# A change to a kernel

A Trainium2 kernel in raw Bass. Each change is traced through the code before it is run; then its result is given, and at the end why.

## The inputs

The reference program's inputs, by name, type and shape:

~~~text
x: float32 [8, 512, 512]
ctx_1024: float32 [8, 512, 512]
L0_xattn_Wq: float32 [512, 512]
L0_xattn_bq: float32 [512]
L0_xattn_Wk: float32 [512, 512]
L0_xattn_bk: float32 [512]
L0_xattn_Wv: float32 [512, 512]
L0_xattn_bv: float32 [512]
L0_xattn_Wo: float32 [512, 512]
L0_xattn_bo: float32 [512]
L0_ffn_U1: float32 [512, 128]
L0_ffn_V1: float32 [128, 2048]
L0_ffn_b1: float32 [2048]
L0_ffn_U2: float32 [2048, 128]
L0_ffn_V2: float32 [128, 512]
L0_ffn_b2: float32 [512]
~~~

## The kernel

This version passes the check below. Parts that the changes do not touch are left out, as marked.

~~~python
import concourse.bass as bass
from concourse import mybir
from contextlib import ExitStack
FP32 = mybir.dt.float32
F32R = mybir.dt.float32r
BF16 = mybir.dt.bfloat16
ALU = mybir.AluOpType
ACT = mybir.ActivationFunctionType
AXIS_X = mybir.AxisListType.X
B, S, D = 8, 512, 512
P = 128
H, HD = 16, 32
NT = S // P
NK = D // P
HG = P // HD
NG = H // HG
# ... lines 17 to 21 left out
UNITS = 10
A_UNITS, B_UNITS = HG, HG
TERMS = ((0, 0), (0, 1), (1, 0))
def wait_apart(eng, met, count, sem, value):
    if not isinstance(value, int):
        value = eng.to_reg(value)
    eng.wait_ge(met, count)
    eng.wait_ge(sem, value)
def attention_phase(nc, x, ctx_in, Wq, bq, Wk, bk, Wv, bv, Wo, bo, x1_dram):
    with ExitStack() as ctx:
        def sb(name, shape, dt=FP32):
            return ctx.enter_context(nc.sbuf_tensor(name, shape, dt))
        def sem(name):
            return ctx.enter_context(nc.semaphore(name))
        wqT = sb("wqT", [P, 2, NK, D], F32R)
        wkT = sb("wkT", [P, 2, NK, D], F32R)
        wvT = sb("wvT", [P, 2, NK, D], F32R)
        woT = sb("woT", [P, 2, NK, D], F32R)
        xnT = sb("xnT", [P, 2, NK, S], F32R)
        cxT = sb("cxT", [P, 2, NK, S], F32R)
        attnT = sb("attnT", [P, 2, NK, S], F32R)
        QLO, QHI, KHI, KLO = range(4)
# ... lines 44 to 53 stand in the diff
        negmax = sb("negmax", [P, NT, HG])
        bo_all = sb("bo_all", [P, D])
        ident = sb("ident", [P, P])
        ident16 = sb("ident16", [P, P], BF16)
        mask16 = sb("mask16", [P, P], BF16)
        ones32 = sb("ones32", [P, HD])
        ones_row = sb("ones_row", [1, P])
        bqc = sb("bqc", [P, NK])
        bkc = sb("bkc", [P, NK])
        bvc = sb("bvc", [P, NK])
# ... lines 64 to 75 left out
        stack_made = sem("stack_made")
        w_ready = sem("w_ready")
# ... lines 78 to 81 left out
        x_loaded = sem("x_loaded")
        ctx_loaded = sem("ctx_loaded")
        gen_ready = sem("gen_ready")
        rounded = sem("rounded")
        evacuated = sem("evacuated")
# ... lines 87 to 94 left out
        av0_done = sem("av0_done")
        av_done = sem("av_done")
        recip_done = sem("recip_done")
        attn_scaled = sem("attn_scaled")
        attn_rounded = sem("attn_rounded")
        attn_ready = sem("attn_ready")
        stats_done = sem("stats_done")
        mv_done = sem("mv_done")
        var_done = sem("var_done")
        rstd_done = sem("rstd_done")
# ... lines 105 to 137 stand in the diff
            if kind == "first":
                return width(AHEAD)
            sofar = width(AHEAD) + width(in_step("first"))
            if kind == "tail":
                return sofar + (B - 2) * width(in_step("mid")) + width(in_step("last"))
            return b * width(in_step("mid")) + (sofar - width(in_step("mid")))
# ... lines 144 to 148 left out
        def use(b, kind, key):
            return before(b, kind, len) + uses_of(kind).index(key)
        def split(b, kind, key):
            l = uses_of(kind)
# ... lines 153 to 164 stand in the diff
                return "A", u
            if u < A_UNITS + B_UNITS:
                return "B", u - A_UNITS
# ... lines 168 to 186 stand in the diff
                    for row, pair in enumerate((slice(QHI, KHI + 1), slice(QLO, KHI + 1, 2), slice(QHI, KLO + 1, 2))):
                        sp.dma_start(qs[row * HD:(row + 1) * HD, slot, :, h, :].bitcast(FP32),
                                     qk[rows, pair, :].bitcast(FP32)).then_inc(stacked, 16)
            def stack_max(slot):
                for half in range(2):
                    sp.dma_start(qs[M_ROW + half:M_ROW + half + 1, slot, 0, :, :].bitcast(FP32),
                                 mrow[half * HG:(half + 1) * HG, :].bitcast(FP32)).then_inc(m_stacked, 16)
            def store_x1(b, at, kind):
                for t in range(NT):
                    sp.wait_ge(evacuated, use(at, kind, ("o", t)) + 1)
# ... lines 197 to 204 stand in the diff
                sp.dma_start(c[:, :], b_.rearrange("(m p) -> p m", p=P), allow_slow_non_contiguous=True).then_inc(small_loaded, 16)
            sp.dma_start(attn[0:1, :], bo.rearrange("(a n) -> a n", a=1)).then_inc(bo_loaded, 16)
            sp.wait_ge(w_ready, NK)
            load_weight(3, Wo)
            sp.wait_ge(stack_made, 4)
            for n in (0, 1):
                sp.wait_ge(evacuated, use(None, "ahead", ("k", n - 2)) + 1)
# ... lines 212 to 227 stand in the diff
                        stack(g % 2, range(1))
                    if looks_ahead(kind, g):
                        sp.wait_ge(evacuated, use(b, kind, ("m", g)) + 1)
                        stack_max((g + 1) % 2)
                    if projects(kind, g):
                        stack(g % 2, range(1, HG))
# ... lines 234 to 240 stand in the diff
        @block.gpsimd
        def _(pool):
            pool.memset(ident[:, :], 0.0).then_inc(const_step, 1)
            pool.wait_ge(const_step, 1)
            pool.affine_select(out=ident[:, :], in_=ident[:, :], compare_op=ALU.not_equal, fill=1.0,
# ... lines 246 to 251 left out
            pool.affine_select(out=mask16[:, :], in_=mask16[:, :], compare_op=ALU.is_ge, fill=MASKED,
# ... lines 253 to 255 left out
            def rstds(done):
                wait_apart(pool, const_step, 2, mv_done, done * NT + NT)
                pool.tensor_scalar(varp[:, :], mv[:, :, 1], EPS, None, ALU.add).then_inc(var_done, 1)
# ... lines 259 to 261 left out
            for slot in range(2):
                pool.memset(qs[M_ROW:P, slot, :, :, :].bitcast(FP32), 0.0).then_inc(stack_made, 1)
            pool.wait_ge(stack_made, 2)
            for slot in range(2):
                pool.memset(qs[M_ROW:M_ROW + 2, slot, 1, :, :].bitcast(FP32), 1.0).then_inc(stack_made, 1)
            pool.wait_ge(stack_made, 4)
            rstds(0)
            def causal(view):
                pool.affine_select(out=view, in_=view, compare_op=ALU.is_ge, fill=0.0, base=0,
# ... lines 271 to 277 stand in the diff
                    wait_apart(pool, const_step, 7, exp_done, units + A_UNITS)
                    causal(pa[:, :, 0:P])
                    wait_apart(pool, const_step, 7, exp_done, units + A_UNITS + B_UNITS)
                    causal(pb[:, :, 0:P])
                    causal(pb[:, :, K_HI:S])
                    wait_apart(pool, const_step, 7, exp_done, units + UNITS)
                    causal(pc4[:, :, 0:P])
                    pool.wait_ge(av0_done, grp + 1)
                    pool.wait_ge(masked, grp * 4 + 4)
                    pool.tensor_tensor(pa[:, :, K_LO:S], pa[:, :, K_LO:S], pb[:, :, 0:S - K_LO], ALU.add).then_inc(folded, 1)
                    pool.wait_ge(folded, grp * 3 + 1)
                    pool.tensor_tensor(pa[:, :, K_MID:S], pa[:, :, K_MID:S], pc4, ALU.add).then_inc(folded, 1)
                    pool.wait_ge(folded, grp * 3 + 2)
                    pool.tensor_tensor(pa[:, :, K_HI:S], pa[:, :, K_HI:S], pb[:, :, K_HI:S], ALU.add).then_inc(folded, 1)
                    if g == 1 and kind != "last":
                        rstds(b + 1)
                    if g >= 2:
                        pool.wait_ge(x_loaded, b * 32 + (32 if kind == "last" else 48))
                        pool.wait_ge(evacuated, use(None, "ahead", ("bo",)) + 1)
                        for t in range((g - 2) * 2, (g - 1) * 2):
                            pool.tensor_tensor(xbuf[:, t, :], xbuf[:, t, :], bo_all[:, :], ALU.add).then_inc(residual_ready, 1)
            steps(pool, step)
        @block.scalar
        def _(act):
            def gen(kind, key):
                ps = bank(kind, key)
                return ps[:, :].rearrange("p (k t) -> p k t", k=NK) if key[0] in "cx" else ps[:, :]
            def hi(out, b, kind, key, bias=None):
                act.wait_ge(gen_ready, use(b, kind, key) + 1)
                if bias is None:
                    nc.scalar.activation(out, gen(kind, key), ACT.Copy).then_inc(rounded, 1)
                else:
                    nc.scalar.activation(out, gen(kind, key), ACT.Identity, bias=bias).then_inc(rounded, 1)
            def weight_hi(i):
                for k in range(NK):
                    n = i * NK + k
                    act.wait_ge(w_ready, n + 1)
                    nc.scalar.activation(WEIGHTS[i][0][:, 0, k, :], weight_ps[n % 6][:, :], ACT.Copy).then_inc(w_rounded, 1)
            def token_hi(b, kind, name, t):
                hi((cxT if name == "c" else xnT)[:, 0, :, t * P:(t + 1) * P], b, kind, (name, t))
            def attn_hi(grp, g):
                act.wait_ge(attn_scaled, grp + 1)
                nc.scalar.activation(attnT[:, 0, g, :], attn[:, :], ACT.Identity, bias=bvc[:, g:g + 1]).then_inc(attn_rounded, 1)
            weight_hi(0)
            for name in "cx":
                for t in range(NT):
                    token_hi(None, "ahead", name, t)
            weight_hi(1)
            act.wait_ge(small_loaded, 48)
            for g in (-2, -1):
                if g == -1:
                    act.wait_ge(stacked, 16 * STACK_DMAS)
# ... lines 330 to 336 stand in the diff
                    mt = (g + 2) % NG
                    for u in range(UNITS):
                        act.wait_ge(score_ready, units + u + 1)
                        nc.scalar.activation(probs[:, u, :], score_ps[u % 2][:, :], ACT.Exp, scale=SCALE).then_inc(exp_done, 1)
                        if u == 8 and not (kind == "first" and g == 0):
                            attn_hi(grp - 1, (g - 1) % NG)
                        if g == 2 and kind != "last" and u in X_AT:
                            token_hi(b, kind, "x", X_AT.index(u))
                    if projects(kind, g):
                        act.wait_ge(stacked, (grp + 2) * (16 * STACK_DMAS))
                        halves = [(QHI, "q", bqc), (KHI, "k", bkc)]
                        for half, name, bias in halves[::-1] if g == 2 else halves:
                            hi(qk[:, half, :], b, kind, (name, g), bias[:, mt:mt + 1])
                    if g == 1 and kind != "last":
                        for t in range(NT):
                            token_hi(b, kind, "c", t)
# ... lines 353 to 355 left out
        def _(dve):
            def gen(kind, key):
                ps = bank(kind, key)
                return ps[:, :].rearrange("p (k t) -> p k t", k=NK) if key[0] in "cx" else ps[:, :]
            def lo(out, hi_half, b, kind, key, bias=None):
                dve.wait_ge(rounded, split(b, kind, key) + 1)
                hi_half = hi_half.bitcast(FP32)
                if bias is None:
                    nc.vector.tensor_tensor(out, gen(kind, key), hi_half, ALU.subtract).then_inc(evacuated, 1)
                else:
                    nc.vector.scalar_tensor_tensor(out, gen(kind, key), bias, hi_half, ALU.add, ALU.subtract).then_inc(evacuated, 1)
            def weight_lo(i):
                for k in range(NK):
                    n = i * NK + k
                    dve.wait_ge(w_rounded, n + 1)
                    nc.vector.tensor_tensor(WEIGHTS[i][0][:, 1, k, :], weight_ps[n % 6][:, :],
                                            WEIGHTS[i][0][:, 0, k, :].bitcast(FP32), ALU.subtract).then_inc(w_split, 1)
            def tile_stats(t):
                nc.vector.bn_stats(stats[:, t, :], xbuf[:, t, :]).then_inc(stats_done, 1)
# ... lines 375 to 383 left out
            def token_lo(b, kind, name, t):
                to, cols = cxT if name == "c" else xnT, slice(t * P, (t + 1) * P)
                lo(to[:, 1, :, cols], to[:, 0, :, cols], b, kind, (name, t))
            def maxima(n_units, u):
                dve.wait_ge(max_ready, n_units + u + 1)
                kind, j = unit(u)
                ps = max_ps[u % 2]
                def take(out, in_):
                    return nc.vector.tensor_reduce(out, in_, AXIS_X, ALU.max, negate=True)
                if kind == "A":
                    take(negmax[:, 3, j:j + 1], ps[:, :]).then_inc(max_done, 1)
                elif kind == "B":
                    take(negmax[:, 0, j:j + 1], ps[:, 0:P])
                    take(negmax[:, 2, j:j + 1], ps[:, P:S]).then_inc(max_done, 1)
                else:
                    take(negmax[:, 1, 2 * j:2 * j + 2], ps[:, :].rearrange("p (h k) -> p h k", h=2)).then_inc(max_done, 1)
            def split_maxima(n):
                dve.wait_ge(max_done, n * UNITS + UNITS)
# ... lines 402 to 405 left out
            def maxima_out(b, kind, g):
                dve.wait_ge(gen_ready, use(b, kind, ("m", g)) + 1)
                nc.vector.tensor_copy(mrow[:, :], bank(kind, ("m", g))[0:2 * HG, :]).then_inc(evacuated, 1)
            def attn_scale(b, kind, grp):
                if kind != "first" or grp:
                    if not (isinstance(grp, int) and grp == 0):
                        dve.wait_ge(attn_ready, grp)
                dve.wait_ge(av_done, grp + 1)
                nc.vector.reciprocal(attn[:, :], den_ps[:, :]).then_inc(recip_done, 1)
                dve.wait_ge(recip_done, grp + 1)
                nc.vector.tensor_tensor(attn[:, :], out_ps[:, :], attn[:, :], ALU.mult).then_inc(attn_scaled, 1)
            def attn_lo(grp, g):
# ... lines 418 to 432 stand in the diff
            mean_and_variance(0)
            weight_lo(0)
            dve.wait_ge(gen_ready, use(None, "ahead", ("bo",)) + 1)
            nc.vector.tensor_copy(bo_all[:, :], bank("ahead", ("bo",))[:, :]).then_inc(evacuated, 1)
            normalise(0)
            for name in "cx":
                for t in range(NT):
                    token_lo(None, "ahead", name, t)
            weight_lo(1)
            dve.wait_ge(small_loaded, 48)
            for g in (-2, -1):
# ... lines 444 to 466 stand in the diff
                        lo(qk[:, QLO, :], qk[:, QHI, :], b, kind, ("q", g), bqc[:, mt:mt + 1])
                    def k_lo():
# ... lines 469 to 479 stand in the diff
                                tile_stats(u // 2)
# ... lines 481 to 502 stand in the diff
                n = use(b, kind, key)
                if kind != "ahead" or n >= 2:
                    pe.wait_ge(evacuated, n - 1)
                return bank(kind, key)
            def transposed(ps, of):
# ... lines 508 to 528 stand in the diff
                    n = i * NK + k
# ... lines 530 to 550 stand in the diff
                kind, j = unit(u)
                ps = max_ps[u % 2]
                def scores(h, qt, c0, c1):
                    nc.tensor.matmul(ps[:, c0:c1], qs[0:M_ROW, slot, 0, h, qt * P:(qt + 1) * P],
                                     qs[0:M_ROW, slot, 1, h, 0:c1 - c0], start=True, stop=False)
                def mask(c):
                    return nc.tensor.matmul(ps[:, c:c + P], ident16[:, :], mask16[:, :], start=False, stop=True)
                if kind == "A":
                    scores(j, 3, 0, S)
                    done = mask(3 * P)
                elif kind == "B":
# ... lines 562 to 570 left out
            def score_unit(units, slot, u):
# ... lines 572 to 574 left out
                ps = score_ps[u % 2]
# ... lines 576 to 580 left out
                elif kind == "B":
                    scores(j, 3, 2 * P, 2 * P, S)
                    done = scores(j, 1, P, 0, 3 * P)
                else:
                    scores(2 * j, 2, 2 * P, 0, 2 * P)
                    done = scores(2 * j + 1, 2, 2 * P, 2 * P, S)
                done.then_inc(score_ready, 1)
            def maxima_across(b, kind, g, n):
                ps = claim(b, kind, ("m", g))
                pe.wait_ge(max_lo, n + 1)
                for t in range(NT):
# ... lines 592 to 601 stand in the diff
            weight(0)
            pe.wait_ge(bo_loaded, 16)
            pe.wait_ge(const_step, 7)
            nc.tensor.matmul(claim(None, "ahead", ("bo",))[:, :], ones_row[:, :], attn[0:1, :],
# ... lines 606 to 708 stand in the diff
            return ctx.enter_context(nc.sbuf_tensor(name, shape, dt))
        def sem(name):
            return ctx.enter_context(nc.semaphore(name))
# ... lines 712 to 715 left out
        u1 = sb("u1", [P, 2, NK, R], F32R)
        v1 = sb("v1", [P, 2, FF], F32R)
        u2 = sb("u2", [P, 2, NF, R], F32R)
        v2 = sb("v2", [P, 2, D], F32R)
# ... lines 720 to 731 left out
        xnT = sb("xn2T", [P, 2, NK, S], F32R)
# ... lines 733 to 747 left out
        x_loaded = sem("f_x_loaded")
        w_rounded = sem("f_w_rounded")
        w_split = sem("f_w_split")
        gen_ready = sem("f_gen_ready")
        rounded = sem("f_rounded")
        evacuated = sem("f_evacuated")
# ... lines 754 to 771 left out
        def use(j, last, key):
            if j is None:
                return FIRST.index(key)
            return j * len(STEP) + (len(FIRST) + (LAST if last else STEP).index(key))
        def bank(j, last, key):
            l = FIRST if j is None else LAST if last else STEP
            return gen_ps[l.index(key) % GENS]
# ... lines 779 to 783 left out
        def _(sp):
            def load(j):
                sp.dma_start(xa[:, :, :], x1_dram[bass.ds(j, 1), :, :].rearrange("a (t p) d -> p (a t) d", p=P)).then_inc(x_loaded, 16)
            load(0)
            sp.dma_start(u1_raw[:, :, :], U1.rearrange("(k p) r -> p k r", p=P)).then_inc(w_loaded[0], 16)
# ... lines 789 to 793 left out
            def step(j, last):
                if not last:
                    sp.wait_ge(y_ready, j * NT + NT)
                    load(j + 1)
                for t in range(NT):
                    sp.wait_ge(evacuated, use(j, last, ("o", t)) + 1)
                    sp.dma_start(out[bass.ds(j, 1), t * P:(t + 1) * P, :].rearrange("a p d -> (a p) d"),
                                 y[:, t, :]).then_inc(stored, 16)
# ... lines 802 to 806 left out
        def _(pool):
# ... lines 808 to 819 left out
            def step(j, last):
                pool.wait_ge(x_loaded, j * 16 + 16)
                pool.wait_ge(normed, j * NT + NT)
                pool.wait_ge(evacuated, 1)
                if not (isinstance(j, int) and j == 0):
                    pool.wait_ge(stored, j * (16 * NT))
                for t in range(NT):
                    pool.tensor_tensor(y[:, t, :], xa[:, t, :], b2_all[:, :], ALU.add).then_inc(y_ready, 1)
                if not last:
                    rstds(j + 1)
# ... lines 830 to 834 left out
        def _(act):
# ... lines 836 to 854 left out
            def step(j, last):
                tiles = j * NF
                for m in range(NF + 1):
                    if m < NF:
                        act.wait_ge(h_ready, tiles + m + 1)
                        if not (isinstance(j, int) and j == 0 and m < RING):
                            act.wait_ge(h_split, tiles + m + 1 - RING)
                        nc.scalar.activation(gelu[:, m % RING, :], h_ps[m % BANKS][:, :], ACT.Gelu_apprx_tanh,
                                             bias=b1c[:, m:m + 1]).then_inc(gelu_done, 1)
                    if m >= 1:
                        n = m - 1
                        act.wait_ge(gelu_done, tiles + n + 1)
                        if not (isinstance(j, int) and j == 0 and n < RING):
                            act.wait_ge(h_used, tiles + n + 1 - RING)
                        nc.scalar.activation(hT[:, n % RING, 0, :], gelu[:, n % RING, :], ACT.Copy).then_inc(h_rounded, 1)
                    if not last and m - 1 in T_AT:
                        tile_hi(j, T_AT[m - 1])
                act.wait_ge(h_used, tiles + NF)
                nc.scalar.activation(qT[:, 0, :], q_ps[:, :], ACT.Copy).then_inc(q_rounded, 1)
                if not last:
                    p_hi(j)
# ... lines 876 to 880 left out
        def _(dve):
            def minus(out, whole, hi_half):
                return nc.vector.tensor_tensor(out, whole, hi_half.bitcast(FP32), ALU.subtract)
            def tile_lo(j, t):
                dve.wait_ge(rounded, splits(j, t) + 1)
                cols = slice(t * P, (t + 1) * P)
# ... lines 887 to 918 left out
            def step(j, last):
                tiles = j * NF
                for m in range(NF):
                    dve.wait_ge(h_rounded, tiles + m + 1)
                    minus(hT[:, m % RING, 1, :], gelu[:, m % RING, :], hT[:, m % RING, 0, :]).then_inc(h_split, 1)
                    if not last:
                        if m == 9:
                            norm_stats(j + 1)
                        if m == 11:
                            normalise(j + 1)
                        if m in T_AT:
                            tile_lo(j, T_AT[m])
                dve.wait_ge(q_rounded, j + 1)
                minus(qT[:, 1, :], q_ps[:, :], qT[:, 0, :]).then_inc(q_split, 1)
                if not last:
                    p_lo(j)
                for t in range(NT):
                    dve.wait_ge(gen_ready, use(j, last, ("o", t)) + 1)
                    dve.wait_ge(y_ready, j * NT + t + 1)
                    nc.vector.tensor_tensor(y[:, t, :], bank(j, last, ("o", t))[:, :], y[:, t, :], ALU.add).then_inc(evacuated, 1)
# ... lines 939 to 943 left out
        def _(pe):
            def claim(j, last, key):
                n = use(j, last, key)
                if j is not None or n >= GENS:
                    pe.wait_ge(evacuated, n - GENS + 1)
                return bank(j, last, key)
# ... lines 950 to 953 left out
            def tile(j, t, batch):
                ps = claim(j, False, ("x", t))
# ... lines 956 to 959 left out
            def first_product(j):
                ps = claim(j, False, "p")
# ... lines 962 to 971 left out
            def step(j, last):
# ... lines 973 to 993 left out
                for t in range(NT):
                    ps = claim(j, last, ("o", t))
# ... lines 996 to 1020 left out
~~~

## The check

Each version is built for the chip and then run in the instruction-level simulator with its race detector on. The run must end, and the outputs must be finite and agree with the reference within bounds. A version can fail by a data race, a semaphore race, a deadlock, NaN or inf, wrong values, a read of memory that it has not written, or a refusal by the build. The simulator fills memory that was never written with NaN and refuses most reads of bytes that still belong to an earlier tile.

## Change 1, to the kernel above

~~~diff
--- before.py
+++ after.py
@@ -44,10 +44,9 @@
         qk = sb("qk", [P, 4, S], F32R)
         M_ROW = 3 * HD
         qs = sb("qs", [P, 2, 2, HG, S], F32R)
-        v = sb("v", [P, NT, D])
+        vc = sb("vc", [P, 2, NT, D])
         probs = sb("probs", [P, UNITS, S])
         xbuf = sb("xbuf", [P, NT, D])
-        cbuf = sb("cbuf", [P, NT, D])
         attn = sb("attn", [P, S])
         max_split = sb("max_split", [P, NT, 2, HG])
         mrow = sb("mrow", [2 * HG, S], F32R)
@@ -105,33 +104,40 @@
         normed = sem("normed")
         residual_ready = sem("residual_ready")
         x1_stored = sem("x1_stored")
-        CTXS = [("c", t) for t in range(NT)]
-        XS = [("x", t) for t in range(NT)]
-        VALUES = [("v", t) for t in range(NT)]
-        OUTS = [("o", t) for t in range(NT)]
-        AHEAD = [("bo",)] + CTXS + XS + [("q", -2), ("k", -2), ("q", -1), ("k", -1)] + VALUES + [("m", -1)]
+        def keys(name, n=NT):
+            return [(name, t) for t in range(n)]
+        AHEAD = [("bo",)] + keys("c") + keys("x") + [("q", -2), ("k", -2), ("q", -1), ("k", -1)] + keys("v") + [("m", -1)]
+        def with_scores(kind, g):
+            if kind == "last" and g >= 2:
+                return []
+            return [[("q", 0)], [("q", 1)], [("v", 0), ("v", 1)], [("q", 3), ("v", 2)]][g]
+        def with_maxima(kind, g):
+            if kind == "last" and g >= 2:
+                return []
+            outs = [] if kind == "first" else [("o", 0), ("o", 1)]
+            return [[("k", 0)] + outs, [("k", 1)], [("k", 2), ("q", 2)], [("k", 3), ("v", 3)]][g]
+        def k_at(kind, g):
+            return 7 if len(with_maxima(kind, g)) == 1 else 5
         def in_step(kind):
             uses = []
             for g in range(NG):
+                uses += with_scores(kind, g)
                 if g == 2 and kind != "last":
-                    uses += XS
-                if projects(kind, g):
-                    uses += [("k", g), ("q", g)] if g == 2 else [("q", g), ("k", g)]
+                    uses += keys("x")
+                uses += with_maxima(kind, g)
                 if looks_ahead(kind, g):
                     uses.append(("m", g))
                 if g == 0 and kind != "first":
-                    uses += OUTS
+                    uses += [("o", 2), ("o", 3)]
                 if g == 1 and kind != "last":
-                    uses += CTXS
-                if g == NG - 1 and kind != "last":
-                    uses += VALUES
+                    uses += keys("c")
             return uses
         def projects(kind, g):
             return not (kind == "last" and g >= 2)
         def looks_ahead(kind, g):
             return not (kind == "last" and g == NG - 1)
         def uses_of(kind):
-            return {"ahead": AHEAD, "tail": OUTS}.get(kind) or in_step(kind)
+            return {"ahead": AHEAD, "tail": keys("o")}.get(kind) or in_step(kind)
         def before(b, kind, width):
             if kind == "ahead":
                 return 0
@@ -153,12 +159,14 @@
             return before(b, kind, splits) + splits(l[:l.index(key)])
         def bank(kind, key):
             return gen_ps[uses_of(kind).index(key) % 2]
+        assert B % 2 == 0
         for kind in ("ahead", "first", "mid"):
             assert len(uses_of(kind)) % 2 == 0
         def steps(eng, step):
             step(0, "first")
-            with eng.Fori(1, B - 1) as b:
-                step(b, "mid")
+            with eng.Fori(0, (B - 2) // 2) as pair:
+                step(pair * 2 + 1, "mid", 1)
+                step(pair * 2 + 2, "mid", 0)
             step(B - 1, "last")
         def unit(u):
             if u < A_UNITS:
@@ -168,19 +176,20 @@
             return "C", u - A_UNITS - B_UNITS
         K_LO, K_MID, K_HI = P, 2 * P, 3 * P
         GROUP = NG * UNITS
-        X_AT = (2, 4, 7, 9)
+        X_AT = (6, 7, 8, 9)
         AV0_AT, AV1_AT = 8, 8
-        LEAD = (1, 1, 1, 6)
+        LEAD = (1, 1, 12, 6)
+        FILLED_BY = (10, 10, 6, 10)
         STACK_DMAS = 3 * HG
         weight_ps = score_ps + max_ps + [out_ps, den_ps]
-        WEIGHTS = ((wqT, probs[:, 0:NK, :]), (wkT, probs[:, NK:2 * NK, :]), (wvT, v[:, :, :]), (woT, probs[:, 0:NK, :]))
+        WEIGHTS = ((wqT, probs[:, 0:NK, :]), (wkT, probs[:, NK:2 * NK, :]), (wvT, vc[:, 1, :, :]), (woT, probs[:, 0:NK, :]))
         block = ctx.enter_context(nc.Block())
         @block.sync
         def _(sp):
             def load_weight(i, w):
                 sp.dma_start(WEIGHTS[i][1], w.rearrange("(m p) n -> p m n", p=P)).then_inc(w_loaded[i], 16)
             def load_tokens(to, of, b, loaded):
-                sp.dma_start(to[:, :, :], of[bass.ds(b, 1), :, :].rearrange("a (t p) d -> p (a t) d", p=P)).then_inc(loaded, 16)
+                sp.dma_start(to, of[bass.ds(b, 1), :, :].rearrange("a (t p) d -> p (a t) d", p=P)).then_inc(loaded, 16)
             def stack(slot, heads=range(HG)):
                 for h in heads:
                     rows = slice(h * HD, (h + 1) * HD)
@@ -197,8 +206,8 @@
                     sp.dma_start(x1_dram[bass.ds(b, 1), t * P:(t + 1) * P, :].rearrange("a p d -> (a p) d"),
                                  xbuf[:, t, :]).then_inc(x1_stored, 16)
             load_weight(0, Wq)
-            load_tokens(xbuf, x, 0, x_loaded)
-            load_tokens(cbuf, ctx_in, 0, ctx_loaded)
+            load_tokens(xbuf[:, :, :], x, 0, x_loaded)
+            load_tokens(vc[:, 0, :, :], ctx_in, 0, ctx_loaded)
             load_weight(1, Wk)
             load_weight(2, Wv)
             for b_, c in ((bq, bqc), (bk, bkc), (bv, bvc)):
@@ -212,16 +221,21 @@
                 stack(n)
             sp.wait_ge(evacuated, use(None, "ahead", ("m", -1)) + 1)
             stack_max(0)
-            def step(b, kind):
+            def step(b, kind, odd=None):
                 if kind == "first":
+                    sp.wait_ge(w_ready, 3 * NK)
                     sp.wait_ge(gen_ready, use(None, "ahead", ("x", NT - 1)) + 1)
-                    load_tokens(xbuf, x, b + 1, x_loaded)
-                if kind != "last":
-                    load_tokens(cbuf, ctx_in, b + 1, ctx_loaded)
+                    load_tokens(xbuf[:, :, :], x, b + 1, x_loaded)
+                odd = b % 2 if odd is None else odd
+                if kind == "first":
+                    load_tokens(vc[:, 1 - odd, :, :], ctx_in, b + 1, ctx_loaded)
+                elif kind != "last":
+                    wait_apart(sp, stack_made, 4, av_done, b * NG)
+                    load_tokens(vc[:, 1 - odd, :, :], ctx_in, b + 1, ctx_loaded)
                 for g in range(NG):
                     if g == 2 and kind != "last":
                         sp.wait_ge(gen_ready, use(b, kind, ("x", NT - 1)) + 1)
-                        load_tokens(xbuf, x, b, x_loaded)
+                        load_tokens(xbuf[:, :, :], x, b, x_loaded)
                     if projects(kind, g):
                         wait_apart(sp, stack_made, 4, score_ready, b * GROUP + UNITS * (g + 1))
                         sp.wait_ge(evacuated, use(b, kind, both(kind, g)) + 1)
@@ -234,7 +248,7 @@
                     if g == 0 and kind != "first":
                         store_x1(b - 1, b, kind)
                         sp.wait_ge(x1_stored, b * (16 * NT))
-                        load_tokens(xbuf, x, (b + 1) if kind == "mid" else b, x_loaded)
+                        load_tokens(xbuf[:, :, :], x, (b + 1) if kind == "mid" else b, x_loaded)
             steps(sp, step)
             store_x1(B - 1, None, "tail")
             sp.wait_ge(x1_stored, 16 * NT * B)
@@ -271,7 +285,7 @@
                                    pattern=[[0, HG], [1, P]], channel_multiplier=-1).then_inc(masked, 1)
             pa, pb, pc = probs[:, 0:HG, :], probs[:, HG:2 * HG, :], probs[:, 2 * HG:UNITS, :]
             pc4 = pc.rearrange("p c (h q) -> p (c h) q", h=2)
-            def step(b, kind):
+            def step(b, kind, odd=None):
                 for g in range(NG):
                     grp = b * NG + g
                     units = b * GROUP + g * UNITS
@@ -330,7 +344,7 @@
                 hi(qk[:, QHI, :], None, "ahead", ("q", g), bqc[:, g + 2:g + 3])
                 hi(qk[:, KHI, :], None, "ahead", ("k", g), bkc[:, g + 2:g + 3])
                 weight_hi(g + 4)
-            def step(b, kind):
+            def step(b, kind, odd=None):
                 for g in range(NG):
                     grp = b * NG + g
                     units = b * GROUP + g * UNITS
@@ -418,15 +432,13 @@
                 dve.wait_ge(attn_rounded, grp + 1)
                 nc.vector.scalar_tensor_tensor(attnT[:, 1, g, :], attn[:, :], bvc[:, g:g + 1],
                                                attnT[:, 0, g, :].bitcast(FP32), ALU.add, ALU.subtract).then_inc(attn_ready, 1)
-            def values(b, kind):
-                for t in range(NT):
-                    dve.wait_ge(gen_ready, use(b, kind, ("v", t)) + 1)
-                    nc.vector.tensor_copy(v[:, t, :], bank(kind, ("v", t))[:, :]).then_inc(evacuated, 1)
-            def outs(b, at, kind):
-                for t in range(NT):
-                    dve.wait_ge(gen_ready, use(at, kind, ("o", t)) + 1)
-                    dve.wait_ge(residual_ready, b * NT + t + 1)
-                    nc.vector.tensor_tensor(xbuf[:, t, :], bank(kind, ("o", t))[:, :], xbuf[:, t, :], ALU.add).then_inc(evacuated, 1)
+            def value(b, kind, t, half):
+                dve.wait_ge(gen_ready, use(b, kind, ("v", t)) + 1)
+                nc.vector.tensor_copy(vc[:, half, t, :], bank(kind, ("v", t))[:, :]).then_inc(evacuated, 1)
+            def out_tile(b, at, kind, t):
+                dve.wait_ge(gen_ready, use(at, kind, ("o", t)) + 1)
+                dve.wait_ge(residual_ready, b * NT + t + 1)
+                nc.vector.tensor_tensor(xbuf[:, t, :], bank(kind, ("o", t))[:, :], xbuf[:, t, :], ALU.add).then_inc(evacuated, 1)
             dve.wait_ge(x_loaded, 16)
             for t in range(NT):
                 tile_stats(t)
@@ -444,23 +456,27 @@
                 lo(qk[:, QLO, :], qk[:, QHI, :], None, "ahead", ("q", g), bqc[:, g + 2:g + 3])
                 lo(qk[:, KLO, :], qk[:, KHI, :], None, "ahead", ("k", g), bkc[:, g + 2:g + 3])
                 weight_lo(g + 4)
-            values(None, "ahead")
+            for t in range(NT):
+                value(None, "ahead", t, 0)
             for u in range(UNITS):
                 maxima(0, u)
             split_maxima(0)
             maxima_out(None, "ahead", -1)
-            def step(b, kind):
+            def step(b, kind, odd=None):
+                other = 1 - (b % 2 if odd is None else odd)
                 for g in range(NG):
                     grp = b * NG + g
                     mt = (g + 2) % NG
-                    tiles_of_x = g == 2 and kind != "last"
                     if not (kind == "first" and g == 0):
                         attn_scale(b, kind, grp - 1)
-                        if tiles_of_x:
-                            token_lo(b, kind, "x", 0)
-                            token_lo(b, kind, "x", 1)
+                    if g == 2 and kind != "last":
+                        value(b, kind, 0, other)
+                        value(b, kind, 1, other)
+                        token_lo(b, kind, "x", 0)
+                        token_lo(b, kind, "x", 1)
+                    if not (kind == "first" and g == 0):
                         attn_lo(grp - 1, (g - 1) % NG)
-                    if tiles_of_x:
+                    if g == 2 and kind != "last":
                         token_lo(b, kind, "x", 2)
                         token_lo(b, kind, "x", 3)
                     def q_lo():
@@ -469,11 +485,15 @@
                         lo(qk[:, KLO, :], qk[:, KHI, :], b, kind, ("k", g), bkc[:, mt:mt + 1])
                     if projects(kind, g) and g != 2:
                         q_lo()
+                    if g == 3 and kind != "last":
+                        value(b, kind, 2, other)
                     if looks_ahead(kind, g):
                         for u in range(UNITS):
                             maxima(b * GROUP + (g + 1) * UNITS, u)
-                            if projects(kind, g) and u == (5 if g == 2 else 7):
+                            if projects(kind, g) and u == k_at(kind, g):
                                 k_lo()
+                            if g == 0 and kind != "first" and u == 8:
+                                out_tile(b - 1, b, kind, 0)
                             if g == 1 and kind != "last" and u % 2 and u < 2 * NT:
                                 if u == 1:
                                     dve.wait_ge(x_loaded, b * 32 + 32)
@@ -481,22 +501,26 @@
                         split_maxima(grp + 1)
                         if g == 1 and kind != "last":
                             mean_and_variance(b + 1)
-                    if projects(kind, g) and g == 2:
+                    if g == 0 and kind != "first":
+                        out_tile(b - 1, b, kind, 1)
+                    if g == 2 and projects(kind, g):
                         q_lo()
+                    if g == 3 and kind != "last":
+                        value(b, kind, 3, other)
                     if looks_ahead(kind, g):
                         maxima_out(b, kind, g)
                     if g == 0 and kind != "first":
-                        outs(b - 1, b, kind)
+                        out_tile(b - 1, b, kind, 2)
+                        out_tile(b - 1, b, kind, 3)
                     if g == 1 and kind != "last":
                         for t in range(NT):
                             token_lo(b, kind, "c", t)
                         normalise(b + 1)
-                    if g == NG - 1 and kind != "last":
-                        values(b, kind)
             steps(dve, step)
             attn_scale(None, "tail", B * NG - 1)
             attn_lo(B * NG - 1, NG - 1)
-            outs(B - 1, None, "tail")
+            for t in range(NT):
+                out_tile(B - 1, None, "tail", t)
         @block.tensor
         def _(pe):
             def claim(b, kind, key):
@@ -508,21 +532,25 @@
                 for k in range(4):
                     done = nc.tensor.transpose(ps[:, k * P:(k + 1) * P], of(k), ident[:, :])
                 return done
-            def product(ps, left, right):
-                todo = [(k, i, j) for k in range(NK) for i, j in TERMS]
-                def issue(n):
-                    k, i, j = todo[n]
-                    return nc.tensor.matmul(ps[:, :], left(i, k), right(j, k), start=(n == 0), stop=(n == len(todo) - 1))
-                return len(todo), issue
-            def q_product(ps, mt):
-                return product(ps, lambda i, k: wqT[:, i, k, mt * P:(mt + 1) * P], lambda j, k: xnT[:, j, k, :])
-            def k_product(ps, mt):
-                return product(ps, lambda i, k: wkT[:, i, k, mt * P:(mt + 1) * P], lambda j, k: cxT[:, j, k, :])
+            def product(b, kind, key):
+                ps = claim(b, kind, key)
+                name, n = key
+                cols = slice(((n + 2) if name in "qk" else n) % NK * P, ((n + 2) if name in "qk" else n) % NK * P + P)
+                for k in range(NK):
+                    for i, j in TERMS:
+                        left, right = {"q": (wqT[:, i, k, cols], xnT[:, j, k, :]), "k": (wkT[:, i, k, cols], cxT[:, j, k, :]),
+                                       "v": (cxT[:, i, k, cols], wvT[:, j, k, :]), "o": (attnT[:, i, k, cols], woT[:, j, k, :])}[name]
+                        done = nc.tensor.matmul(ps[:, :], left, right, start=(k == 0 and (i, j) == TERMS[0]),
+                                                stop=(k == NK - 1 and (i, j) == TERMS[-1]))
+                        if k == NK - 1 and (i, j) == TERMS[-1]:
+                            done.then_inc(gen_ready, 1)
+                        yield
+            def products(b, kind, which):
+                for key in which:
+                    yield from product(b, kind, key)
             def whole(made):
-                n, issue = made
-                for i in range(n):
-                    done = issue(i)
-                done.then_inc(gen_ready, 1)
+                for _ in made:
+                    pass
             def weight(i):
                 pe.wait_ge(w_loaded[i], 16)
                 for k in range(NK):
@@ -530,21 +558,13 @@
                     if n >= 6:
                         pe.wait_ge(w_split, n - 5)
                     transposed(weight_ps[n % 6], lambda m: WEIGHTS[i][1][:, m, k * P:(k + 1) * P]).then_inc(w_ready, 1)
-            def c_tile(b, kind, t):
+            def c_tile(b, kind, t, half):
                 ps = claim(b, kind, ("c", t))
-                transposed(ps, lambda k: cbuf[:, t, k * P:(k + 1) * P]).then_inc(gen_ready, 1)
+                transposed(ps, lambda k: vc[:, half, t, k * P:(k + 1) * P]).then_inc(gen_ready, 1)
             def x_tile(b, kind, t):
                 ps = claim(b, kind, ("x", t))
                 pe.wait_ge(normed, (0 if kind == "ahead" else b + 1) * NT + (t + 1))
                 transposed(ps, lambda k: xbuf[:, t, k * P:(k + 1) * P]).then_inc(gen_ready, 1)
-            def values(b, kind):
-                for t in range(NT):
-                    whole(product(claim(b, kind, ("v", t)), lambda i, k: cxT[:, i, k, t * P:(t + 1) * P],
-                                  lambda j, k: wvT[:, j, k, :]))
-            def outs(b, kind):
-                for t in range(NT):
-                    whole(product(claim(b, kind, ("o", t)), lambda i, k: attnT[:, i, k, t * P:(t + 1) * P],
-                                  lambda j, k: woT[:, j, k, :]))
             def max_unit(units, slot, u):
                 if not (isinstance(units, int) and units + u < 2):
                     pe.wait_ge(max_done, units + u - 1)
@@ -592,10 +612,10 @@
                     done = nc.tensor.transpose(ps[0:2 * HG, t * P:(t + 1) * P],
                                                max_split[:, t, :, :].rearrange("p s h -> p (s h)"), ident[:, :])
                 done.then_inc(gen_ready, 1)
-            def weigh(g, kt, of):
+            def weigh(g, kt, half, of):
                 for h in range(HG):
                     done = nc.tensor.matmul(out_ps[h * HD:(h + 1) * HD, kt * P:S],
-                                            v[:, kt, g * P + h * HD:g * P + (h + 1) * HD], of(h),
+                                            vc[:, half, kt, g * P + h * HD:g * P + (h + 1) * HD], of(h),
                                             start=(kt == 0), stop=(kt == 2))
                 return done
             pe.wait_ge(ident_made, 1)
@@ -606,103 +626,91 @@
                              start=True, stop=True).then_inc(gen_ready, 1)
             pe.wait_ge(ctx_loaded, 16)
             for t in range(NT):
-                c_tile(None, "ahead", t)
+                c_tile(None, "ahead", t, 0)
             for t in range(NT):
                 x_tile(None, "ahead", t)
             weight(1)
             pe.wait_ge(w_split, NK)
             pe.wait_ge(evacuated, use(None, "ahead", ("x", NT - 1)) + 1)
             for g in (-2, -1):
-                whole(q_product(claim(None, "ahead", ("q", g)), g + 2))
+                whole(product(None, "ahead", ("q", g)))
                 pe.wait_ge(w_split, 2 * NK)
-                whole(k_product(claim(None, "ahead", ("k", g)), g + 2))
+                whole(product(None, "ahead", ("k", g)))
                 weight(g + 4)
             pe.wait_ge(w_split, 4 * NK)
-            values(None, "ahead")
+            whole(products(None, "ahead", keys("v")))
             pe.wait_ge(stacked, 16 * STACK_DMAS)
             for u in range(UNITS):
                 max_unit(0, 0, u)
             maxima_across(None, "ahead", -1, 0)
             pa, pb, pc = probs[:, 0:HG, :], probs[:, HG:2 * HG, :], probs[:, 2 * HG:UNITS, :]
-            def step(b, kind):
+            def step(b, kind, odd=None):
+                half = b % 2 if odd is None else odd
                 for g in range(NG):
                     grp = b * NG + g
                     units = b * GROUP + g * UNITS
-                    mt = (g + 2) % NG
-                    tiles_of_x = g == 2 and kind != "last"
-                    fill = []
-                    if projects(kind, g) and not tiles_of_x:
-                        nq, issue = q_product(claim(b, kind, ("q", g)), mt)
-                        fill = [(issue, i, i == nq - 1) for i in range(nq)]
-                    def filler(n):
-                        for issue, i, last in fill[:n]:
-                            done = issue(i)
-                            if last:
-                                done.then_inc(gen_ready, 1)
-                        del fill[:n]
-                    filler(LEAD[g])
+                    todo = with_scores(kind, g)
+                    fill = products(b, kind, todo)
+                    left = len(todo) * NK * len(TERMS)
+                    def go(n):
+                        nonlocal left
+                        for _ in range(min(n, left)):
+                            next(fill)
+                            left -= 1
+                        if not left:
+                            next(fill, None)
+                    go(LEAD[g])
                     pe.wait_ge(m_stacked, grp * 32 + 32)
                     for u in range(UNITS):
                         score_unit(units, g % 2, u)
-                        filler(-(-len(fill) // (UNITS - u)))
-                        if tiles_of_x and u in X_AT:
+                        go(-(-left // max(1, FILLED_BY[g] - u)))
+                        if g == 2 and kind != "last" and u in X_AT:
                             x_tile(b, kind, X_AT.index(u))
                         if u == AV0_AT:
                             pe.wait_ge(masked, grp * 4 + 1)
-                            if kind == "first":
-                                if g == 0:
-                                    pe.wait_ge(evacuated, use(None, "ahead", ("v", NT - 1)) + 1)
-                                else:
-                                    pe.wait_ge(attn_scaled, grp)
+                            if g == 0 and kind == "first":
+                                pe.wait_ge(evacuated, use(None, "ahead", ("v", NT - 1)) + 1)
                             else:
                                 if g == 0:
                                     pe.wait_ge(evacuated, use(b, kind, ("q", 0)))
                                 pe.wait_ge(attn_scaled, grp)
-                            weigh(g, 0, lambda h: pa[:, h, :]).then_inc(av0_done, 1)
-                    if projects(kind, g):
-                        nk, issue = k_product(claim(b, kind, ("k", g)), mt)
-                        fill += [(issue, i, i == nk - 1) for i in range(nk)]
+                            weigh(g, 0, half, lambda h: pa[:, h, :]).then_inc(av0_done, 1)
+                    todo = with_maxima(kind, g)
+                    fill = products(b, kind, todo)
+                    left = len(todo) * NK * len(TERMS)
                     if looks_ahead(kind, g):
-                        filler(2)
                         pe.wait_ge(stacked, (grp + 2) * (16 * STACK_DMAS))
+                    if g == 0 and kind != "first":
+                        pe.wait_ge(attn_ready, b * NG)
                     for u in range(UNITS):
                         if looks_ahead(kind, g):
                             max_unit(units + UNITS, (g + 1) % 2, u)
-                        if tiles_of_x and u < 5:
-                            filler(-(-len(fill) // (5 - u)))
-                            if u == 4:
-                                pe.wait_ge(evacuated, use(b, kind, ("x", NT - 1)) + 1)
-                                nq, issue = q_product(claim(b, kind, ("q", g)), mt)
-                                fill += [(issue, i, i == nq - 1) for i in range(nq)]
-                        else:
-                            filler(-(-len(fill) // max(1, UNITS - u - (0 if tiles_of_x else 2))))
+                        if u:
+                            go(-(-left // max(1, (UNITS if len(todo) > 1 else 8) - u)))
                         if u == AV1_AT:
                             pe.wait_ge(masked, grp * 4 + 3)
-                            weigh(g, 1, lambda h: pb[:, h, 0:S - K_LO])
-                    weigh(g, 3, lambda h: pb[:, h, K_HI:S])
+                            weigh(g, 1, half, lambda h: pb[:, h, 0:S - K_LO])
+                    weigh(g, 3, half, lambda h: pb[:, h, K_HI:S])
                     pe.wait_ge(masked, grp * 4 + 4)
-                    weigh(g, 2, lambda h: pc[:, h // 2, (h % 2) * K_MID:(h % 2 + 1) * K_MID])
+                    weigh(g, 2, half, lambda h: pc[:, h // 2, (h % 2) * K_MID:(h % 2 + 1) * K_MID])
                     if looks_ahead(kind, g):
                         maxima_across(b, kind, g, grp + 1)
                     if g == 1 and kind != "last":
                         pe.wait_ge(ctx_loaded, b * 16 + 32)
-                        c_tile(b, kind, 0)
-                        c_tile(b, kind, 1)
+                        c_tile(b, kind, 0, 1 - half)
+                        c_tile(b, kind, 1, 1 - half)
                     pe.wait_ge(folded, grp * 3 + 3)
                     for h in range(HG):
                         done = nc.tensor.matmul(den_ps[h * HD:(h + 1) * HD, :], ones32[:, :], pa[:, h, :], start=True, stop=True)
                     done.then_inc(av_done, 1)
                     if g == 0 and kind != "first":
-                        pe.wait_ge(attn_ready, b * NG)
-                        outs(b, kind)
+                        whole(products(b, kind, [("o", 2), ("o", 3)]))
                     if g == 1 and kind != "last":
-                        c_tile(b, kind, 2)
-                        c_tile(b, kind, 3)
-                    if g == NG - 1 and kind != "last":
-                        values(b, kind)
+                        c_tile(b, kind, 2, 1 - half)
+                        c_tile(b, kind, 3, 1 - half)
             steps(pe, step)
             pe.wait_ge(attn_ready, B * NG)
-            outs(None, "tail")
+            whole(products(None, "tail", keys("o")))
 def ffn_phase(nc, x1_dram, U1, V1, b1, U2, V2, b2, out):
     with ExitStack() as ctx:
         def sb(name, shape, dt=FP32):
~~~

### Trace

1. The hunks in order.
- Buffers: `v` and `cbuf` become `vc` [P,2,NT,D].
- Key lists: `with_scores` and `with_maxima` set a new order on the two generic PSUM banks, which moves counts of `gen_ready` and `evacuated`.
- `steps`: three loop trips of two batches each, with `odd` passed as 1 then 0.
- Constants: X_AT (6,7,8,9), LEAD (1,1,12,6), FILLED_BY (10,10,6,10). Raw Wv goes to `vc[:,1]`.
- SP: context loads go to `vc[:,1-odd]`, behind `w_ready` 12 or `av_done` b*NG.
- Pool and ACT: only the signature of `step`.
- DVE: `value` and `out_tile` issue one tile at a time, at new places.
- PE: product generators, `c_tile` and `weigh` with a half, output products among the maxima, and `filler(2)` removed.
- Tail: the same four output products.

2. Space. `v` and `cbuf` were 8 KiB per partition each, and `vc` is 2*4*512*4 = 16 KiB. There is no growth.

3. Batch numbers. pair = 0,1,2 gives b = 1,2 / 3,4 / 5,6, with `odd` 1,0 each time, equal to b%2. The last step has b = 7. The largest dynamic `b + 1` is 7, inside B = 8.

4. Bank parity. `AHEAD` has 18 keys. `first` has 3+7+9+5 = 24 and `mid` has 28, all even. `last` has 7+3+1+0 = 11, so tail o0 takes bank 0, the bank of the last ("m",2). The claim there requires only uses through n-2. Could PE overwrite ("m",2) before DVE reads it? `pe.wait_ge(attn_ready, B * NG)` stands first, and DVE issues that `attn_lo` after the g=2 `maxima_out`, whose completed copy is also what feeds `stack_max` and group 3's scores. Closed.

5. Does the PE order equal the `in_step` order?
- g=0: q0; k0,o0,o1; m; o2,o3.
- g=1: q1; k1; m; c0-3.
- g=2: v0,v1 take 12 matmuls of lead, then 2 at each of u=0..5, so they end before `x_tile` at u=6; then x0-3; k2,q2; m.
- g=3: q3,v2; k3,v3; m.

They agree. `go` reaches zero left in each loop, because the last divisor is 1.

6. DVE order.
- g=0: `q_lo`, `k_lo` at u=5 (7 in `first`), o0 at u=8, o1, m, o2, o3.
- g=1: q1, k1 at u=7, m, c0-3.
- g=2: v0, v1, x0-3, k2, q2, m.
- g=3: q3, v2, k3 at u=5, v3, m.

Same order, so the `evacuated` counts name the right uses. ACT rounds q0,k0 / q1,k1,c / x,k2,q2 / q3,k3, the same relative order. The body of `splits` is left out, so its filter cannot be read; its relative key order is consistent.

7. Can maxima and products block each other? `max_unit(u)` waits for units through u-2. In mid g=0 there are 36 matmuls, 4 at each of u=1..9: k0 ends at u=3, o0 at u=6, o1 at u=9. DVE stops for k0 after maximum 5, and k0 is already issued. The o1 claim at u=7 requires k0 evacuated; PE reaches it because `max_unit(7)` requires only unit 5. DVE takes o0 after unit 8, then o1 after `split_maxima`, which is all `maxima_across` needs.
In a one-key stretch, 12 matmuls from u=1 go 2,2,2,2,2,1,1, ending at u=7. DVE blocks after maximum 7, and PE reaches u=7 with unit 5 done.
In g=2, 24 matmuls put k2's end at u=4 and q2's at u=9. In g=3 k3 ends at u=4, and v3's claim needs v2, which DVE takes before its loop. No cycle.

8. X tiles in g=2. x2 at u=8 claims x0's bank. ACT rounds x0 after exp 6, and DVE subtracts x0 and x1 before `attn_lo`. `attn_lo` needs `attn_hi`, which ACT issues at u=8 ahead of x2. x3 at u=9 needs x1, also ahead of `attn_lo`. The x0 claim needs v0, behind only `attn_scale` of an already finished group. It proceeds.

9. The new wait before the mid g=0 maxima: `pe.wait_ge(attn_ready, b * NG)`. DVE needs `attn_rounded`, and ACT gives it at u=8 of g=0's scores, which PE has issued by then. `attn_scale` needs `av_done` of the previous group. Closed.

10. Is `cxT` and `xnT` data complete when read? The v0 claim waits for c0..c2 evacuated and reads tile 0; v1's waits for c3 and reads tile 1. k2 is later. The removed explicit wait on x3 before q2 is replaced by q2's own claim: the keys run x3,k2,q2, and `n - 1` covers x3. k1, the last reader of the old `cxT`, and q1, the last of the old `xnT`, precede the transposes whose `gen_ready` lets ACT overwrite them; matmuls complete in program order, as the Trainium skill's TensorE page states. v2 and v3 read the new `cxT` before the next g=1.

11. Lifetimes in `vc`. Ahead: context 0 in half 0 is transposed before the ahead v products, whose `gen_ready` lets `value` overwrite it. Half 1 holds raw Wv; `sp.wait_ge(w_ready, 3 * NK)` = 12 covers `weight(2)`, n=8..11, before context 1 lands. For b=1, `odd`=1, the load goes into half 0, last read by batch 0's `weigh`. `wait_apart(sp, stack_made, 4, av_done, b * NG)` waits for 4, whose last increment rides a den matmul after every `weigh` of batch 0. For b=6, half 1 is free at 24. `value` writes half `other` only after v0, v1, v2, v3 products, all later than the four `c_tile` reads; the current batch reads `half`.

12. Are the values evacuated before the first `weigh`? For mid and last at g=0, `evacuated >= use(("q",0))` equals every earlier use, v3 and m included. `first` waits for ahead v3. The restructured branch keeps `attn_scaled, grp` for all others.

13. `ctx_loaded`: each load starts after PE has passed the previous value (16 before x3 of ahead; b*16+16 before `av_done` b*NG). At most one load is in flight, so a count cannot be met by a mixture.

14. Does SP stall at the step head? `av_done` b*NG needs scores, masks and folds of the earlier batch; its `stack_max` was issued already, and all stacks PE waits for in that batch too. The x load in `first` merely gains a wait for weight 2, which needs no later SP work except loads already issued.

15. `attnT` reuse: `av_done` in g=0 precedes o2,o3, so could ACT write `attnT[:,0,0]` too early? `attn_hi` for that group follows exp 8 of g=1, whose score follows o3 on PE. Closed. `xbuf` stores wait for each o key; `residual_ready` for b-1 was finished in its g=2,3, before out_tile needs it.

16. Operands: `value` copies fp32 PSUM to SBUF; `c_tile` transposes fp32 as before; `vc` slices keep the earlier [P,128] and [P,32] shapes. `left` is a local of `step`, so `nonlocal` binds. The doubled loop body adds register-held waits; how the builder allots registers is not printed and stays a residual risk.

17. Weighing: no fault found. The riskiest new access is the context DMA into the half that held the previous batch's values, closed by the `av_done, b * NG` wait. The forecast is that the version passes.

Verdict before the run: it passes the check (chance of passing: 86 in 100).

### Result

The version passed the check.

## Why change 1 passed

A near version deadlocked:

~~~text
DeadlockException: Deadlock detected!
simulate(): machine quiescent with 65 timeline(s) still parked — deadlock:
  core 0 I-100: parked on SemWait { wait: SyncWait { sync_type: semaphore, id: 118, ant_name: Some("evacuated"), wait_mode: sem_ge_imm, wait_value: Some(20), wait_reg: None }, receive_overhead_ns: 0 }
  core 0 I-1155: parked on SemWait { wait: SyncWait { sync_type: semaphore, id: 116, ant_name: Some("gen_ready"), wait_mode: sem_ge_imm, wait_value: Some(20), wait_reg: None }, receive_overhead_ns: 8 }
[cut]
~~~

From that version to this one:

~~~diff
--- before.py
+++ after.py
@@ -117,4 +117,6 @@
             outs = [] if kind == "first" else [("o", 0), ("o", 1)]
             return [[("k", 0)] + outs, [("k", 1)], [("k", 2), ("q", 2)], [("k", 3), ("v", 3)]][g]
+        def k_at(kind, g):
+            return 7 if len(with_maxima(kind, g)) == 1 else 5
         def in_step(kind):
             uses = []
@@ -179,5 +181,4 @@
         LEAD = (1, 1, 12, 6)
         FILLED_BY = (10, 10, 6, 10)
-        K_AT = (5, 7, 5, 5)
         STACK_DMAS = 3 * HG
         weight_ps = score_ps + max_ps + [out_ps, den_ps]
@@ -490,5 +491,5 @@
                         for u in range(UNITS):
                             maxima(b * GROUP + (g + 1) * UNITS, u)
-                            if projects(kind, g) and u == K_AT[g]:
+                            if projects(kind, g) and u == k_at(kind, g):
                                 k_lo()
                             if g == 0 and kind != "first" and u == 8:
@@ -686,5 +687,5 @@
                             max_unit(units + UNITS, (g + 1) % 2, u)
                         if u:
-                            go(-(-left // (UNITS - u)))
+                            go(-(-left // max(1, (UNITS if len(todo) > 1 else 8) - u)))
                         if u == AV1_AT:
                             pe.wait_ge(masked, grp * 4 + 3)
~~~

The place where the two versions part is `first`, g = 0 (the one-key stretches at g = 1 have the same margin in this version), where PE mixes the k product with the maxima while DVE stops among them in `k_lo`. There `with_maxima` yields only `("k", 0)`, 12 matmuls. With divisor `8 - u` they go 2,2,2,2,2,1,1 over u = 1..7. `k_at` returns 7, so DVE takes maximum 7 before blocking. `max_unit` at u = 7 needs only unit 5, so PE always reaches the last k matmul.

The near version divided by `UNITS - u`, giving 2,2,2,1,1,1,1,1,1, so k0 ended at u = 9. `K_AT[0]` was 5, so DVE stopped after maximum 5. `max_unit` at u = 8 waits for unit 6: a cycle.

The message fits. `AHEAD` holds 18 uses, q0 is use 18 and k0 use 19. `gen_ready` 20 is the wait of `hi` for k0, and `evacuated` 20 matches SP's wait before stacking. The instruction-to-engine match is likely; the message names no engine.

The deciding rule comes from the code: PE must be able to issue the whole k product using only the maxima DVE takes before `k_lo`. At g = 1 the near version had 7, and PE needs unit 7 for u = 9, so that group was already safe by count. Mid g = 0 has 36 matmuls, so k0 ends at u = 3.

The trace in hindsight. Step 7 decided it: it counted the one-key stretch, "2,2,2,2,2,1,1, ending at u=7", against DVE's stop after maximum 7, and the mid counts 4 per unit. Those recount correctly. Step 17 ranked the context DMA into the reused half as riskiest; the near run shows the tighter margin was the k product, which step 7 had already closed. Step 6 left the body of `splits` open and step 16 the builder's registers; the pass settles both for this version in the build and simulator, not on a chip.

To carry over. When products are interleaved with units that another engine drains, count for every batch kind, the first included, at which unit each product's last matmul is issued. Compare it with the unit after which the draining engine stops for that product, plus the two-buffer lead.
